# A change to a kernel

A Trainium2 kernel in raw Bass. Each change is traced through the code before it is run; then its result is given, and at the end why.

## The inputs

The reference program's inputs, by name, type and shape:

~~~text
x: float32 [4, 512, 512]
ctx_1024: float32 [4, 512, 256]
L0_attn_Wq: float32 [512, 512]
L0_attn_Wk: float32 [512, 512]
L0_attn_Wv: float32 [512, 512]
L0_attn_Wo: float32 [512, 512]
L0_attn_splat_positions: float32 [16, 8, 32]
L0_attn_splat_directions: float32 [16, 8, 32]
L0_attn_splat_log_scales: float32 [16, 8]
L0_attn_splat_log_amplitudes: float32 [16, 8]
L0_attn_directional_strength: float32 []
L0_attn_gsa_strength: float32 []
L0_xattn_in_proj_w: float32 [512, 256]
L0_xattn_conv_w: float32 [512, 4]
L0_xattn_conv_b: float32 [512]
L0_xattn_x_proj_w: float32 [48, 512]
L0_xattn_dt_proj_w: float32 [512, 16]
L0_xattn_dt_proj_b: float32 [512]
L0_xattn_A_log: float32 [512, 16]
L0_xattn_D: float32 [512]
L0_ffn_w_gate_up: float32 [4096, 512]
L0_ffn_w_proj: float32 [512, 2048]
~~~

## The kernel

This version passes the check below. Parts that the changes do not touch are left out, as marked.

~~~python
from contextlib import ExitStack
import concourse.bass as bass
from concourse import mybir
F32 = mybir.dt.float32
F32R = mybir.dt.float32r
BF16 = mybir.dt.bfloat16
F16 = mybir.dt.float16
ALU = mybir.AluOpType
ACT = mybir.ActivationFunctionType
AX_X = mybir.AxisListType.X
P = 128
B, S, H = 4, 512, 512
NH, D, NS = 16, 32, 8
DM, DI, DS, DR, DC = 256, 512, 16, 16, 4
HID = 4 * H
GS = 64
KT = H // P
KC = DM // P
NG = NH * D // P
HG = P // D
NT = HID // P
NQ = 3 * KT * P // GS
# ... lines 23 to 27 left out
F_RING = 3
def decoder_layer(nc, x, ctx_in, Wq, Wk, Wv, Wo, pos, dirs, log_scales, log_amps, dir_strength,
                  gsa_strength, in_proj, conv_w, conv_b, x_proj, dt_proj, dt_bias, A_log, D_skip,
                  w_gu, w_proj, out):
    with ExitStack() as stack:
        def sb(name, shape, dt=F32):
            return stack.enter_context(nc.sbuf_tensor(name, shape, dt))
        def sem(name):
            return stack.enter_context(nc.semaphore(name))
# ... lines 37 to 43 left out
        ps = stack.enter_context(nc.psum_tensor("ps", [P, 8, 512], F32))
        W = sb("W", [P, 4, KT, H])
        inT = sb("inT", [P, KC, DI])
        xpT = sb("xpT", [P, KT, P])
        dtT = sb("dtT", [P, DI])
        ident = sb("ident", [P, P])
        identb = sb("identb", [P, P], BF16)
# ... lines 51 to 60 left out
        POSSQ, NPD, NINV, AMP, DIRS, ONEMD, BL, ONEMB = range(8)
# ... lines 62 to 65 left out
        dA = sb("dA", [P, 2, 2, S])
        ST = sb("ST", [P, 2, 2, S])
# ... lines 68 to 70 left out
        X1 = sb("X1", [P, KT, H])
# ... lines 72 to 77 left out
        PT = sb("PT", [P, 2, HG, S])
        QKP = PT[:, 1, :, :].bitcast(F32R)
        U = PT[:, 0, :, :]
# ... lines 81 to 88 left out
        RD = sb("RD", [P, S])
        XD = sb("XD", [P, S])
        GU = sb("GU", [P, 2, KT, 2 * P], BF16)
        WP = sb("WP", [P, 2, H], F32R)
# ... lines 93 to 95 left out
        RS = sb("RS", [P, KT])
        KSUM = sb("KSUM", [P, 2])
        spare = sb("spare", [P, 1])
        s_par, s_const, s_consta, s_setup_pe = sem("s_par"), sem("s_const"), sem("s_consta"), sem("s_setup_pe")
# ... lines 100 to 108 stand in the diff
        s_gsa, s_dist, s_pj2, s_perp, s_gexp, s_gdir, s_aff = (sem(n) for n in (
            "s_gsa", "s_dist", "s_pj2", "s_perp", "s_gexp", "s_gdir", "s_aff"))
        s_kat, s_ka, s_kv, s_kvm, s_den, s_rden, s_num = (sem(n) for n in (
            "s_kat", "s_ka", "s_kv", "s_kvm", "s_den", "s_rden", "s_num"))
        s_lnd, s_wrd, s_lnden, s_qr0 = sem("s_lnd"), sem("s_wrd"), sem("s_lnden"), sem("s_qr0")
        s_stack = [sem(f"s_stack{i}") for i in range(2)]
        s_xs, s_mx, s_tm, s_br, s_brd = (sem(n) for n in ("s_xs", "s_mx", "s_tm", "s_br", "s_brd"))
        s_s, s_exp, s_pv, s_rd, s_nrm, s_at = (sem(n) for n in ("s_s", "s_exp", "s_pv", "s_rd", "s_nrm", "s_at"))
        s_op, s_r1, s_st, s_mv, s_ve, s_rs, s_lnx = (sem(n) for n in (
            "s_op", "s_r1", "s_st", "s_mv", "s_ve", "s_rs", "s_lnx"))
        s_z, s_gate, s_yt, s_r2, s_x2t, s_xh, s_xl = (sem(n) for n in (
            "s_z", "s_gate", "s_yt", "s_r2", "s_x2t", "s_xh", "s_xl"))
        s_gu = [sem(f"s_gu{i}") for i in range(2)]
        s_wp = [sem(f"s_wp{i}") for i in range(2)]
        s_gp, s_up, s_sg, s_h, s_hh, s_hl, s_sq, s_acc, s_dn = (sem(n) for n in (
            "s_gp", "s_up", "s_sg", "s_h", "s_hh", "s_hl", "s_sq", "s_acc", "s_dn"))
        s_rms, s_ms, s_inv, s_r3, s_out = (sem(n) for n in ("s_rms", "s_ms", "s_inv", "s_r3", "s_out"))
        s_cn, s_ct, s_ctc, s_ip, s_xp, s_cv, s_u = (sem(n) for n in (
            "s_cn", "s_ct", "s_ctc", "s_ip", "s_xp", "s_cv", "s_u"))
        s_xd, s_xdc, s_bcw, s_dt, s_abs, s_rel, s_spe, s_ln, s_dl, s_du, s_ya = (sem(n) for n in (
            "s_xd", "s_xdc", "s_bcw", "s_dt", "s_abs", "s_rel", "s_spe", "s_ln", "s_dl", "s_du", "s_ya"))
        s_bc = [sem(f"s_bc{i}") for i in range(2)]
        s_dA, s_dBu, s_scan, s_prod, s_yacc = (sem(n) for n in ("s_dA", "s_dBu", "s_scan", "s_prod", "s_yacc"))
        in_nat = XA[:, 0:2, :].rearrange("p a s -> p (a s)").rearrange("p (e d) -> p e d", d=DM)
        xp_nat = XA[:, 2, :]
        dt_nat = XA[:, 3, 0:KT * DR].rearrange("p (e r) -> p e r", r=DR)
        sp_pos, sp_dir, sp_tmp = (RD[:, 256 + i * D:256 + (i + 1) * D] for i in range(3))
# ... lines 136 to 165 stand in the diff
        early, late = all_halves[:HALVES_EARLY], all_halves[HALVES_EARLY:]
        EARLY_FROM = NT + 1 - HALVES_EARLY
        PROJ_PLACES = (*range(4, 13), 14)
        def tile_halves(t):
# ... lines 170 to 194 left out
        FILL_BANKS = (0, 2, 1, 0, 2, 1, 0, 1, 6, 7, 0, 1, 6, 7, 6, 7)
        GU_USES = NT // 2
        @block.sync
        def _(sp):
            def load_small():
# ... lines 200 to 215 left out
                ):
                    sp.dma_start(dst, src, allow_slow_non_contiguous=True).then_inc(s_par, 16)
                    n += 1
                assert n == N_PAR
            def load_x(b):
                since(sp, s_r1, KT * b)
                sp.dma_start(XIN[:, :, :], x[b].rearrange("(r p) c -> p r c", p=P)).then_inc(s_x, 16)
            def load_ctx(bb):
                since(sp, s_ct, KC * bb)
                sp.dma_start(CN[:, :, :], ctx_in[bb].rearrange("(r p) c -> p r c", p=P)).then_inc(s_cn, 16)
            def load_bc(bb, n):
                if type(bb) is not int or bb > 0 or n >= 2:
                    sp.wait_ge(s_prod, half(bb, n - 2, 1) + 1)
                sp.wait_ge(s_bcw, 16 * bb + 16)
                rows = bc_rows[bb].rearrange("(z n) s -> z n s", z=2)[:, n, :]
                sp.dma_start(BC[:, n % 2, :, :], rows.partition_broadcast(P)).then_inc(s_bc[n % 2], 16)
            def store_bc(bb):
                sp.wait_ge(s_xdc, bb + 1)
                sp.dma_start(bc_rows[bb], XD[DR:DR + 2 * DS, :]).then_inc(s_bcw, 16)
            def load_stack(b, j):
                i = j % 2
                if j >= 2:
                    sp.wait_ge(s_s, 2 * KT * NG * b + 2 * KT * (j - 1))
                else:
                    sp.wait_ge(s_part[j], 32 * KT * b + 64)
                for r, (zq, zk) in enumerate(((0, 0), (0, 1), (1, 0))):
                    for z, dst, part in ((0, QS[i], zq), (1, KS[i], zk)):
                        src = qk_parts[b, z, part, P * j:P * j + P, :].rearrange("(h p) s -> p h s", p=D)
                        sp.dma_start(dst[D * r:D * r + D, :, :].bitcast(F32), src).then_inc(s_stack[i], 16)
# ... lines 245 to 248 left out
            def attention_phase(b, last=False):
# ... lines 250 to 254 left out
                for u, (j, z) in enumerate(UNITS):
                    sp.wait_ge(s_hi, 2 * NG * b + u + 1)
                    sp.dma_start(qk_parts[b, z, 0, P * j:P * j + P, :], QKP[:, u % 2, :].bitcast(F32)).then_inc(s_part[u % 2], 16)
                    sp.wait_ge(s_lo, 2 * NG * b + u + 1)
                    sp.dma_start(qk_parts[b, z, 1, P * j:P * j + P, :], QKP[:, 2 + u % 2, :].bitcast(F32)).then_inc(s_part[u % 2], 16)
# ... lines 260 to 267 left out
            def ffn_phase(b, last):
                for t in range(NT):
                    if t >= 2:
                        sp.wait_ge(s_up, NT * b + t - 1)
                    sp.dma_start(GU[:, t % 2, :, :].rearrange("p k c -> p (k c)"), gu_tiles[t]).then_inc(s_gu[t % 2], 16)
                    if t >= 2:
                        sp.wait_ge(s_dn, NT * b + t - 1)
                    sp.dma_start(WP[:, t % 2, :].bitcast(F32), proj_tiles[t]).then_inc(s_wp[t % 2], 16)
# ... lines 276 to 281 left out
                        load_next_bc(b + 1, tile_halves(t))
                if not last:
                    load_next_bc(b + 1, tile_halves(NT))
                for rt in range(KT):
# ... lines 286 to 292 stand in the diff
                sp.dma_start(w[:, 2, :, :], w_proj.rearrange("(k p) c -> p k c", p=P)[:, :, bass.ds(t * P, P)]).then_inc(s_wt[a], 16)
            def store_weights(t):
                sp.wait_ge(s_wev, 2 * t + 1)
                sp.dma_start(gu_tiles[t], GUo[:, :]).then_inc(s_wst[0], 16)
                sp.wait_ge(s_wev, 2 * t + 2)
                sp.dma_start(proj_tiles[t], WPo.bitcast(F32)).then_inc(s_wst[1], 16)
# ... lines 299 to 302 left out
            for m, w in enumerate((Wq, Wk, Wv, Wo)):
                sp.dma_start(W[:, m, :, :], w.rearrange("(k p) n -> p k n", p=P)).then_inc(s_W, 16)
            sp.wait_ge(s_setup, SETUP_AMP)
            sp.dma_start(amp_bounce, lamp[0:NH, :]).then_inc(s_bounce, 16)
            sp.wait_ge(s_bounce, 16)
            sp.dma_start(par[:, AMP:AMP + 1], amp_bounce.rearrange("h (n o) -> (h n) o", o=1)).then_inc(s_bounce, 16)
            def weight_pair(i, last):
                for a in range(2):
                    t = 2 * i + a
                    if not last:
                        load_weights(t + 2, a)
                    if type(t) is not int or t > 0:
                        store_weights(t - 1)
            weight_pair(0, False)
# ... lines 317 to 328 left out
            for s in s_wst:
                sp.wait_ge(s, 16 * NT)
# ... lines 331 to 336 left out
            sp.wait_ge(s_out, 16 * KT * B)
        @block.gpsimd
        def _(pool):
            def dBu(bb, n, a):
# ... lines 341 to 345 left out
                nc.gpsimd.tensor_tensor(ST[:, a, :, :], DU[:, 2 * a:2 * a + 2, :],
                                        BC[:, n % 2, 0:1, :].broadcast_to((P, 2, S)), ALU.mult).then_inc(s_dBu, 1)
# ... lines 348 to 351 left out
            def add_y(bb, n, a):
# ... lines 353 to 359 left out
                nc.gpsimd.tensor_tensor(ya, ya, ST[:, a, :, :], ALU.add).then_inc(s_yacc, 1)
            def attention_phase(b):
# ... lines 362 to 368 left out
                def low_part(u):
# ... lines 370 to 372 left out
                    nc.gpsimd.tensor_tensor(QKP[:, 2 + u % 2, :], PT[:, 0, u % 2, :], QKP[:, u % 2, :].bitcast(F32),
                                            ALU.subtract).then_inc(s_lo, 1)
# ... lines 375 to 381 left out
                for z in range(2):
                    pool.wait_ge(s_dist, 2 * b + z + 1)
                    pool.wait_ge(s_pj2, 2 * b + z + 1)
                    nc.gpsimd.tensor_tensor(X1[:, 2 * z + 1, :], X1[:, 2 * z, :], X1[:, 2 * z + 1, :], ALU.subtract).then_inc(s_perp, 1)
# ... lines 386 to 391 left out
            def ffn_phase(b, last):
                rstd(b, 1)
                for t in range(NT):
# ... lines 395 to 400 left out
                    dst = RD[:, :] if t == 0 else SQ
# ... lines 402 to 405 left out
                    else:
                        nc.gpsimd.tensor_tensor(RD[:, :], RD[:, :], SQ, ALU.add).then_inc(s_acc, 1)
# ... lines 408 to 414 left out
            def link(ins):
                made[0] += 1
                ins.then_inc(s_pool, 1)
                pool.wait_ge(s_pool, made[0])
            for buf in (xpT[:, :, :], dtT[:, :], ident[:, :], ones_bd[:, :], pos_bd[:, :, :], dir_bd[:, :, :]):
                link(nc.gpsimd.memset(buf, 0.0))
# ... lines 421 to 426 stand in the diff
                link(nc.gpsimd.memset(ones_bd[D * h:D * h + D, NS * h:NS * h + NS], 1.0))
            link(nc.gpsimd.affine_select(out=ident[:, :], in_=ident[:, :], compare_op=ALU.not_equal, fill=1.0, base=0,
                                         pattern=[[-1, P]], channel_multiplier=1))
            link(nc.gpsimd.affine_select(out=head_mask[:, :, :], in_=head_mask[:, :, :], compare_op=ALU.is_ge, fill=0.0,
                                         base=0, pattern=[[-NS, NH], [0, D]], channel_multiplier=1))
# ... lines 432 to 456 stand in the diff
            with pool.Fori(1, B - 1) as b:
                attention_phase(b)
                ffn_phase(b, False)
            attention_phase(B - 1)
            ffn_phase(B - 1, True)
        @block.scalar
        def _(act):
            def exp_dA(bb, n, a):
                g = half(bb, n, a)
                act.wait_ge(s_dl, bb + 1)
                if type(bb) is not int or bb > 0 or n > 0:
                    act.wait_ge(s_scan, g - 1)
                for e in range(2):
                    last = nc.scalar.activation(dA[:, a, e, 1:S], DL[:, 2 * a + e, 1:S], ACT.Exp,
                                                scale=Aneg[:, 2 * a + e, n:n + 1])
                last.then_inc(s_dA, 1)
            def prep_context(bb):
                for k in range(KC):
                    act.wait_ge(s_ct, KC * bb + k + 1)
                    nc.scalar.copy(CT[:, k, :], ps[:, 4 + k, :]).then_inc(s_ctc, 1)
            def prep_in(bb, e):
                act.wait_ge(s_ip, KT * bb + e + 1)
                bank = ps[:, 4 + (2 + e) % 4, :]
                nc.scalar.copy(XP[:, e, :], bank).then_inc(s_xp, 1)
                nc.scalar.activation(U[:, e, :], bank, ACT.Identity, bias=chan[:, 0, e:e + 1],
                                     scale=convw[:, e, DC - 1:DC]).then_inc(s_xp, 1)
            def prep_u(bb, e):
                act.wait_ge(s_cv, 3 * KT * bb + 3 * (e + 1))
                nc.scalar.activation(U[:, e, :], U[:, e, :], ACT.Silu).then_inc(s_u, 1)
# ... lines 486 to 492 stand in the diff
                    since(act, s_dA, 2 * DS * bb)
                nc.scalar.activation(DL[:, e, :], dt_bank(bb, e), ACT.Abs, bias=chan[:, 1, e:e + 1]).then_inc(s_abs, 1)
            def softplus_exp(bb):
                act.wait_ge(s_abs, KT * bb + KT)
                nc.scalar.activation(DL[:, :, :], DL[:, :, :], ACT.Exp, scale=-1.0).then_inc(s_spe, 1)
# ... lines 498 to 500 left out
            def prep_skip(bb, e):
                act.wait_ge(s_u, KT * bb + e + 1)
                nc.scalar.activation(YA[:, e, :], U[:, e, :], ACT.Copy, scale=chan[:, 2, e:e + 1]).then_inc(s_ya, 1)
            def bias_row(b, j):
                act.wait_ge(s_tm, NG * b + j + 1)
                since(act, s_brd, 16 * NG * b + 16 * j)
# ... lines 507 to 509 left out
            def splat_exps(b):
                for z in range(2):
                    act.wait_ge(s_perp, 2 * b + z + 1)
                    nc.scalar.activation(X1[:, 2 * z, :], X1[:, 2 * z, :], ACT.Exp, scale=par[:, NINV:NINV + 1])
                    nc.scalar.activation(X1[:, 2 * z + 1, :], X1[:, 2 * z + 1, :], ACT.Exp,
                                         scale=par[:, NINV:NINV + 1]).then_inc(s_gexp, 1)
# ... lines 516 to 518 left out
            def inverse_start(b, j):
                act.wait_ge(s_pv, KT * NG * b + KT * (j + 1))
                nc.scalar.activation(RD[:, :], ps[:, 7, :], ACT.Ln).then_inc(s_lnd, 1)
                act.wait_ge(s_lnd, NG * b + j + 1)
                nc.scalar.activation(RD[:, :], RD[:, :], ACT.Exp, scale=-1.0).then_inc(s_rd, 1)
            def x_transposed(b):
                for r in range(KT):
                    act.wait_ge(s_fill, 4 * KT * b + r + 1)
                    nc.scalar.copy(XA[:, r, :], ps[:, FILL_BANKS[r], :]).then_inc(s_ev, 1)
            def attention_phase(b):
                first = type(b) is int and b == 0
                load_exp_ln()
                for r in range(2 * KT):
                    if r >= KT:
                        act.wait_ge(s_fill, 4 * KT * b + r + 1)
                        nc.scalar.copy(V[:, r - KT, :], ps[:, FILL_BANKS[r], :]).then_inc(s_ev, 1)
                    for n, a in fill_halves(r, first):
                        exp_dA(b, n, a)
                for u in range(2 * NG):
                    bank = ps[:, FILL_BANKS[2 * KT + u], :]
# ... lines 539 to 543 left out
                    nc.scalar.square(PT[:, 0, 2 + u % 2, :], bank).then_inc(s_q32, 1)
                    if u >= 2:
                        act.wait_ge(s_part[u % 2], 32 * KT * b + 32 * (u // 2))
                    nc.scalar.copy(QKP[:, u % 2, :], bank).then_inc(s_hi, 1)
# ... lines 548 to 557 left out
                for j in range(NG):
# ... lines 559 to 561 left out
                    if j == 1:
                        act.wait_ge(s_kat, b + 1)
                        nc.scalar.copy(QAK[:, 2, :], ps[:, 1, :]).then_inc(s_ka, 1)
                    for kt in range(KT):
# ... lines 566 to 569 left out
                        for p in range(2):
# ... lines 571 to 579 left out
                            nc.scalar.activation(PT[:, kt % 2, 2 * p:2 * p + 2, :], ps[:, 2 + 2 * p:4 + 2 * p, :],
                                                 ACT.Exp, scale=SCALE).then_inc(s_exp, 1)
                        if j == 0 and kt == 0:
                            splat_exps(b)
                        if j == NG - 1 and kt == 0:
                            act.wait_ge(s_den, b + 1)
                            nc.scalar.activation(X1[:, 2, :], ps[:, 0, :], ACT.Ln, bias=par[:, EPS:EPS + 1]).then_inc(s_lnden, 1)
                            act.wait_ge(s_lnden, b + 1)
                            nc.scalar.activation(X1[:, 2, :], X1[:, 2, :], ACT.Exp, scale=-1.0).then_inc(s_rden, 1)
# ... lines 589 to 591 left out
            def ffn_phase(b, last):
                if not last:
                    prep_context(b + 1)
                for i, r in enumerate(ROWS1):
                    act.wait_ge(s_lnx, 3 * KT * b + i + 1)
                    nc.scalar.activation(V[:, r, :], X1[:, r, :], ACT.Silu).then_inc(s_z, 1)
# ... lines 598 to 604 left out
                for t in range(NT + 1):
                    if t > 0:
# ... lines 607 to 609 left out
                        nc.scalar.copy(HL[:, (t - 1) % 2, :], HT[:, (t - 1) % 2, :]).then_inc(s_hh, 1)
                    if t < NT:
# ... lines 612 to 614 left out
                        nc.scalar.activation(SG[:, t % 2, :], ps[:, (2 * t) % F_RING, :], ACT.Silu).then_inc(s_sg, 1)
# ... lines 616 to 643 left out
            nc.scalar.activation(par[:, 9:10], par[:, 9:10], ACT.Exp, scale=-1.0)
            nc.scalar.activation(par[:, 10:11], par[:, 10:11], ACT.Exp, scale=-1.0).then_inc(s_setup_act, 1)
# ... lines 646 to 648 left out
            nc.scalar.activation(gsc[:, 4:6], gsc[:, 2:4], ACT.Sqrt).then_inc(s_setup_act, 1)
            act.wait_ge(s_setup_pe, 3)
            nc.scalar.copy(inT[:, 0, :], ps[:, 0, :])
            nc.scalar.copy(inT[:, 1, :], ps[:, 1, :])
# ... lines 653 to 685 stand in the diff
                prep_u(0, e)
            with act.Fori(3, NT // 2 - 3) as i:
                weight_pair(i, False)
            prep_xd(0)
            weight_pair(NT // 2 - 3, False)
            for e in range(KT):
                prep_abs(0, e)
            softplus_exp(0)
            softplus_ln(0)
            for e in range(KT):
# ... lines 696 to 702 stand in the diff
            with act.Fori(1, B - 1) as b:
                attention_phase(b)
                ffn_phase(b, False)
            attention_phase(B - 1)
            ffn_phase(B - 1, True)
        @block.vector
        def _(dve):
            def scan_half(bb, n, a):
# ... lines 711 to 715 left out
                nc.vector.tensor_tensor_scan(flat, dA[:, a, :, :].rearrange("p e s -> p (e s)"), flat, 0.0,
                                             ALU.mult, ALU.add).then_inc(s_scan, 1)
                dve.wait_ge(s_scan, g + 1)
                nc.vector.tensor_tensor(st, st, BC[:, n % 2, 1:2, :].broadcast_to((P, 2, S)), ALU.mult).then_inc(s_prod, 1)
            def add_y(bb, n, a):
# ... lines 721 to 726 left out
                nc.vector.tensor_tensor(ya, ya, st, ALU.add).then_inc(s_yacc, 1)
            def conv(bb, e):
                for k in range(DC - 2, -1, -1):
                    s = DC - 1 - k
                    n = 3 * KT * bb + 3 * e + s - 1
                    dve.wait_ge(s_xp, 2 * KT * bb + 2 * (e + 1))
                    since(dve, s_cv, n)
                    nc.vector.scalar_tensor_tensor(out=U[:, e, s:S], in0=XP[:, e, 0:S - s], scalar=convw[:, e, k:k + 1],
                                                   in1=U[:, e, s:S], op0=ALU.mult, op1=ALU.add).then_inc(s_cv, 1)
            def relu_dt(bb, e):
                dve.wait_ge(s_abs, KT * bb + e + 1)
                nc.vector.tensor_scalar(DU[:, e, :], dt_bank(bb, e), chan[:, 1, e:e + 1], 0.0, ALU.add, ALU.max).then_inc(s_rel, 1)
            def softplus_end(bb):
                dve.wait_ge(s_ln, bb + 1)
                dve.wait_ge(s_rel, KT * bb + KT)
                nc.vector.tensor_tensor(DL[:, :, :], DL[:, :, :], DU[:, :, :], ALU.add).then_inc(s_dl, 1)
                dve.wait_ge(s_dl, bb + 1)
                dve.wait_ge(s_u, KT * bb + KT)
                nc.vector.tensor_tensor(DU[:, :, :], DL[:, :, :], U, ALU.mult).then_inc(s_du, 1)
            def layernorm(b, k, add, split=None):
                base = 3 * KT * b + KT * k
                rows = ROWS1 if k == 0 else range(KT)
                for i in range(KT + 1):
                    if i < KT:
# ... lines 751 to 753 left out
                        nc.vector.bn_stats(BST[:, r, :], X1[:, r, :]).then_inc(s_st, 1)
# ... lines 755 to 758 left out
                        nc.vector.tensor_scalar(VE[:, r:r + 1], MV[:, r, 1:2], LN_EPS, None, ALU.add).then_inc(s_ve, 1)
                    if i > 0:
                        r = rows[i - 1]
                        dve.wait_ge(s_rs, base + i)
                        nc.vector.tensor_scalar(X1[:, r, :], X1[:, r, :], MV[:, r, 0:1], RS[:, r:r + 1],
                                                ALU.subtract, ALU.mult).then_inc(s_lnx, 1)
                    if i > 1 and split:
                        split(i - 2)
            def max_tiles(b, j, lo, hi):
                for i in range(lo, hi):
# ... lines 769 to 771 left out
                    nc.vector.tensor_reduce(MX[:, j % 2, qt, h:h + 1], ps[:, n % 2, :], AX_X, ALU.max).then_inc(s_mx, 1)
            def normalise(b, j):
# ... lines 774 to 776 left out
                nc.vector.scalar_tensor_tensor(out=vr, in0=ps[:, 6, :], scalar=par[:, NONEMB:NONEMB + 1],
                                               in1=RD[:, :], op0=ALU.mult, op1=ALU.mult).then_inc(s_nrm, 1)
                dve.wait_ge(s_nrm, NG * b + j + 1)
                nc.vector.scalar_tensor_tensor(out=XA[:, j, :], in0=dr, scalar=2.0, in1=vr,
                                               op0=ALU.subtract, op1=ALU.mult).then_inc(s_wrd, 1)
# ... lines 782 to 817 left out
            def attention_phase(b):
# ... lines 819 to 858 left out
                def add(r):
# ... lines 860 to 862 left out
            def ffn_phase(b, last):
# ... lines 864 to 880 left out
                for t in range(NT + 1):
                    if t > 0:
                        dve.wait_ge(s_hh, NT * b + t)
                        nc.vector.tensor_tensor(HL[:, 2 + (t - 1) % 2, :], HT[:, (t - 1) % 2, :],
                                                HL[:, (t - 1) % 2, :].bitcast(F32), ALU.subtract).then_inc(s_hl, 1)
# ... lines 886 to 906 left out
                nc.vector.tensor_scalar(VE[:, :], ps[:, 3, 0:KT], 1.0 / HID, RMS_EPS, ALU.mult, ALU.add).then_inc(s_ms, 1)
                dve.wait_ge(s_inv, b + 1)
                dve.wait_ge(s_dn, NT * (b + 1))
                def add_ffn(r):
                    nc.vector.scalar_tensor_tensor(out=X1[:, r, :], in0=ps[:, 4 + r, :], scalar=RS[:, r:r + 1],
                                                   in1=X1[:, r, :], op0=ALU.mult, op1=ALU.add).then_inc(s_r3, 1)
                layernorm(b, 2, add_ffn)
            chain = [0]
            def link(ins):
                chain[0] += 1
                ins.then_inc(s_setup, 1)
                dve.wait_ge(s_setup, chain[0])
# ... lines 919 to 939 left out
            link(nc.vector.reduce_sum(par[:, POSSQ:POSSQ + 1], sp_tmp, AX_X))
            link(nc.vector.tensor_tensor(sp_tmp, sp_pos, sp_dir, ALU.mult))
            link(nc.vector.reduce_sum(gsc[:, 6:7], sp_tmp, AX_X))
# ... lines 943 to 947 left out
            link(nc.vector.tensor_scalar(par[:, 9:11], par[:, 9:11], 1.0, None, ALU.add))
            link(nc.vector.reciprocal(par[:, 9:11], par[:, 9:11]))
            link(nc.vector.tensor_copy(par[:, DIRS:DIRS + 1], par[:, 9:10]))
            link(nc.vector.tensor_scalar(par[:, ONEMD:ONEMD + 1], par[:, 9:10], -1.0, 1.0, ALU.mult, ALU.add))
            link(nc.vector.tensor_scalar(par[:, BL:BL + 1], par[:, 10:11], 0.1, 0.05, ALU.mult, ALU.min))
            link(nc.vector.tensor_scalar(par[:, ONEMB:ONEMB + 1], par[:, BL:BL + 1], -1.0, 1.0, ALU.mult, ALU.add))
# ... lines 954 to 958 left out
            dve.wait_ge(s_setup_pe, 5)
            dve.wait_ge(s_const, 2)
            for h in range(HG):
                view = lambda bank: ps[0:D, bank, 0:P].rearrange("d (j h n) -> d j h n", j=NG, h=HG)[:, :, h, :]
# ... lines 963 to 990 stand in the diff
                conv(0, e)
            weight_pair(2, False)
            with dve.Fori(3, NT // 2 - 3) as i:
                weight_pair(i, False)
            weight_pair(NT // 2 - 3, False)
            for e in range(KT):
                relu_dt(0, e)
            weight_pair(NT // 2 - 2, False)
            softplus_end(0)
            weight_pair(NT // 2 - 1, True)
            attention_phase(0)
            ffn_phase(0, False)
            with dve.Fori(1, B - 1) as b:
# ... lines 1004 to 1008 left out
        def _(pe):
            mm = nc.tensor.matmul
            def prep_context(bb):
                pe.wait_ge(s_cn, 16 * bb + 16)
                for k in range(KC):
                    for r in range(KT):
                        last = nc.tensor.transpose(ps[:, 4 + k, r * P:(r + 1) * P], CN[:, r, k * P:(k + 1) * P], ident[:, :])
                    last.then_inc(s_ct, 1)
            def prep_in(bb, e):
                if e == 0:
                    pe.wait_ge(s_ctc, KC * bb + KC)
                for k in range(KC):
                    last = mm(ps[:, 4 + (2 + e) % 4, :], inT[:, k, e * P:(e + 1) * P], CT[:, k, :],
                              start=(k == 0), stop=(k == KC - 1))
                last.then_inc(s_ip, 1)
# ... lines 1024 to 1036 stand in the diff
                if lo == 0 and hi > 0:
                    pe.wait_ge(s_stack[i], 96 * (2 * b + j // 2 + 1))
                if lo == 0 and hi > 0 and j == 0:
                    pe.wait_ge(s_hi, 2 * NG * b + 4)
                for m in range(lo, hi):
# ... lines 1042 to 1045 left out
                    if j > 0 and m == 0:
                        since(pe, s_br, NG * b + j)
                    if j == 2 and m == 1:
                        pe.wait_ge(s_ka, b + 1)
                    mm(ps[:, n % 2, :], QS[i][0:3 * D, h, qt * P:(qt + 1) * P], KS[i][0:3 * D, h, :],
                       start=True, stop=True).then_inc(s_xs, 1)
            def transpose_max(b, j):
                pe.wait_ge(s_mx, 16 * NG * b + 16 * (j + 1))
                for qt in range(KT):
                    last = nc.tensor.transpose(ps[0:HG, 0, qt * P:(qt + 1) * P], MX[:, j % 2, qt, :], ident[:, :])
                last.then_inc(s_tm, 1)
            def values(b, j, kt, bank):
                if bank == 6:
# ... lines 1059 to 1067 left out
            def splat_products(b, pair):
                pe.wait_ge(s_q32, 2 * NG * b + 2 * pair + 2)
# ... lines 1070 to 1100 left out
            def attention_phase(b, last_batch=False):
                for r in range(KT, 4 * KT):
                    bank = ps[:, FILL_BANKS[r], :]
# ... lines 1104 to 1195 left out
            def ffn_phase(b, last_batch):
# ... lines 1197 to 1211 left out
                for t in range(NT + 1):
# ... lines 1213 to 1226 left out
                    if t == 1 and not last_batch:
                        pe.wait_ge(s_xp, 2 * KT * (b + 2))
# ... lines 1229 to 1232 left out
                    if not last_batch:
                        if t == 3:
                            prep_xd(b + 1)
                        if t in (4, 5):
                            prep_dt(b + 1, 2 * (t - 4) + 1)
                pe.wait_ge(s_acc, NT * (b + 1))
                if not last_batch:
                    pe.wait_ge(s_rel, KT * (b + 2))
                for r in range(KT):
                    last = mm(ps[:, 3, r:r + 1], RD[:, r * P:(r + 1) * P], ones[:, 0:1], start=True, stop=True)
# ... lines 1243 to 1245 left out
            for k in range(KC):
                for e in range(KT):
                    last = nc.tensor.transpose(ps[:, k, e * P:(e + 1) * P], in_nat[:, e, k * P:(k + 1) * P], ident[:, :])
            last.then_inc(s_setup_pe, 1)
            n_rows = DR + 2 * DS
            for e in range(KT):
                last = nc.tensor.transpose(ps[:, 2, e * P:e * P + n_rows], xp_nat[0:n_rows, e * P:(e + 1) * P], ident[0:n_rows, 0:n_rows])
            last.then_inc(s_setup_pe, 1)
            for e in range(KT):
                last = nc.tensor.transpose(ps[0:DR, 3, e * P:(e + 1) * P], dt_nat[:, e, :], ident[:, :])
            last.then_inc(s_setup_pe, 1)
            pe.wait_ge(s_setup, SETUP_SPLAT)
            nc.tensor.transpose(ps[0:D, 4, 0:P], sp_pos, ident[:, :]).then_inc(s_setup_pe, 1)
            nc.tensor.transpose(ps[0:D, 5, 0:P], sp_dir, ident[:, :]).then_inc(s_setup_pe, 1)
            pe.wait_ge(s_consta, 2)
# ... lines 1261 to 1288 stand in the diff
            pe.wait_ge(s_wev, 2 * NT)
            x_transposed(0)
            attention_phase(0)
            ffn_phase(0, False)
            with pe.Fori(1, B - 1) as b:
# ... lines 1294 to 1318 left out
~~~

## The check

Each version is built for the chip and then run in the instruction-level simulator with its race detector on. The run must end, and the outputs must be finite and agree with the reference within bounds. A version can fail by a data race, a semaphore race, a deadlock, NaN or inf, wrong values, a read of memory that it has not written, or a refusal by the build. The simulator fills memory that was never written with NaN and refuses most reads of bytes that still belong to an earlier tile.

## Change 1, to the kernel above

~~~diff
--- before.py
+++ after.py
@@ -100,9 +100,9 @@
         s_setup, s_setup_act, s_pool, s_W = sem("s_setup"), sem("s_setup_act"), sem("s_pool"), sem("s_W")
         s_bounce = sem("s_bounce")
         s_wt = [sem(f"s_wt{i}") for i in range(2)]
-        s_wabs, s_wsign, s_wb, s_wscale, s_wmask, s_wss, s_wq, s_wdiff = (sem(n) for n in (
-            "s_wabs", "s_wsign", "s_wb", "s_wscale", "s_wmask", "s_wss", "s_wq", "s_wdiff"))
-        s_qr, s_wtr, s_wev = sem("s_qr"), sem("s_wtr"), sem("s_wev")
+        s_wabs, s_wsign, s_wsum, s_wscale, s_wfloor, s_wdiff, s_wmask, s_wq, s_wval = (sem(n) for n in (
+            "s_wabs", "s_wsign", "s_wsum", "s_wscale", "s_wfloor", "s_wdiff", "s_wmask", "s_wq", "s_wval"))
+        s_wtr, s_wev = sem("s_wtr"), sem("s_wev")
         s_wst = [sem(f"s_wst{i}") for i in range(2)]
         s_x, s_fill, s_ev, s_q32, s_hi, s_lo = (sem(n) for n in ("s_x", "s_fill", "s_ev", "s_q32", "s_hi", "s_lo"))
         s_part = [sem(f"s_part{i}") for i in range(2)]
@@ -136,30 +136,25 @@
         lamp = RD[:, 352:352 + NS]
         gsc = RD[:, 360:376]
         wt = [buf[:, :, :, :].rearrange("p a e s -> p (a e s)")[:, 0:NQ * GS] for buf in (dA, ST)]
-        x1b = X1[:, :, :].rearrange("p k s -> p (k s)").bitcast(BF16)
         xab = XA[:, :, :].rearrange("p k s -> p (k s)").bitcast(BF16)
         QW = NQ * GS
-        wb = [x1b[:, i * QW:(i + 1) * QW] for i in range(2)]
         wab = [xab[:, i * QW:(i + 1) * QW] for i in range(2)]
         vb = V[:, :, :].rearrange("p k s -> p (k s)").bitcast(BF16)
         wsg = [vb[:, i * QW:(i + 1) * QW] for i in range(2)]
         qakb = QAK[:, :, :].rearrange("p k s -> p (k s)").bitcast(BF16)
-        wq_ = [qakb[:, i * QW:(i + 1) * QW] for i in range(2)]
-        wsum = [RD[:, 32 * i:32 * i + NQ] for i in range(2)]
-        wscb = [RD[:, 64 + 32 * i:96 + 32 * i].bitcast(BF16)[:, 0:NQ] for i in range(2)]
-        wth = [RD[:, 128 + 32 * i:128 + 32 * i + NQ] for i in range(2)]
+        wsc = [qakb[:, i * QW:(i + 1) * QW] for i in range(2)]
+        wdf = GU[:, :, :, :].rearrange("p i k c -> p (i k c)")[:, 0:QW]
+        group_ones = RD[:, 0:P // 2].bitcast(BF16)
         GUo = sb("GUo", [P, KT * 2 * P], BF16)
         WPo = KS[1][:, 0, :]
-        def groups(ap):
-            return ap.rearrange("p (g s) -> p g s", s=GS)
-        def wide(ap):
-            return ap.unsqueeze(2).broadcast_to((P, NQ, GS))
         def since(engine, semaphore, count):
             if type(count) is not int or count > 0:
                 engine.wait_ge(semaphore, count)
         block = stack.enter_context(nc.Block())
         def dt_bank(bb, e):
-            return ps[:, 4 + e if type(bb) is int and bb == 0 else F_RING, :]
+            return ps[:, 6 + e % 2 if type(bb) is int and bb == 0 else F_RING, :]
+        def xd_bank(bb):
+            return ps[:, 6 if type(bb) is int and bb == 0 else F_RING, :]
         def half(bb, n, a):
             return 2 * DS * bb + 2 * n + a
         all_halves = [(n, a) for n in range(DS) for a in range(2)]
@@ -286,7 +281,7 @@
                     sp.wait_ge(s_lnx, 3 * KT * b + 2 * KT + rt + 1)
                     sp.dma_start(out[b, rt * P:(rt + 1) * P, :], X1[:, rt, :]).then_inc(s_out, 16)
             def load_weights(t, a):
-                since(sp, s_wb, t - 1)
+                since(sp, s_wtr, 3 * (t - 1))
                 w = wt[a].rearrange("p (m k c) -> p m k c", m=3, k=KT)
                 for m in range(2):
                     sp.dma_start(wt[a][:, m * H:(m + 1) * H], w_gu[bass.ds(t * P + m * HID, P), :]).then_inc(s_wt[a], 16)
@@ -421,6 +416,9 @@
             link(nc.gpsimd.memset(ones[:, :], 1.0))
             link(nc.gpsimd.memset(head_mask[:, :, :], 1.0))
             link(nc.gpsimd.memset(mhalf[:, :], -0.5))
+            link(nc.gpsimd.memset(group_ones, 0.0))
+            for i in range(P // GS):
+                link(nc.gpsimd.memset(group_ones[GS * i:GS * i + GS, GS * i:GS * i + GS], 1.0))
             for i in range(2):
                 link(nc.gpsimd.memset(KS[i][3 * D:3 * D + 1, :, :].bitcast(F32), 1.0))
             for h in range(HG):
@@ -432,25 +430,7 @@
             nc.gpsimd.affine_select(out=head_mask[:, :, :], in_=head_mask[:, :, :], compare_op=ALU.is_ge, fill=0.0,
                                     base=NS - 1, pattern=[[NS, NH], [0, D]], channel_multiplier=-1).then_inc(s_const, 1)
             nc.gpsimd.tensor_copy(identb[:, :], ident[:, :]).then_inc(s_const, 1)
-            def scale_signs(t, a):
-                pool.wait_ge(s_wscale, 3 * t + 2)
-                pool.wait_ge(s_wsign, t + 1)
-                nc.gpsimd.tensor_tensor(groups(wsg[a]), groups(wsg[a]), wide(wscb[a]), ALU.mult).then_inc(s_wss, 1)
-            def weight_pair(i, last):
-                for a in range(2):
-                    t = 2 * i + a
-                    if a == 0 or not last:
-                        scale_signs(t + 1, 1 - a)
-                    pool.wait_ge(s_wdiff, t + 1)
-                    nc.gpsimd.tensor_tensor(wq_[a], wb[a], wq_[a], ALU.add).then_inc(s_qr, 1)
-            scale_signs(0, 0)
-            for i in range(3):
-                weight_pair(i, False)
-            with pool.Fori(3, NT // 2 - 3) as i:
-                weight_pair(i, False)
-            weight_pair(NT // 2 - 3, False)
-            weight_pair(NT // 2 - 2, False)
-            weight_pair(NT // 2 - 1, True)
+            pool.wait_ge(s_wtr, 3 * NT)
             nc.gpsimd.memset(dA[:, :, :, 0:1], 0.0)
             attention_phase(0)
             ffn_phase(0, False)
@@ -486,7 +466,7 @@
             def prep_xd(bb):
                 act.wait_ge(s_xd, bb + 1)
                 since(act, s_bcw, 16 * bb)
-                nc.scalar.copy(XD[:, :], ps[:, F_RING, :]).then_inc(s_xdc, 1)
+                nc.scalar.copy(XD[:, :], xd_bank(bb)).then_inc(s_xdc, 1)
             def prep_abs(bb, e):
                 act.wait_ge(s_dt, KT * bb + e + 1)
                 if e == 0 and (type(bb) is not int or bb > 0):
@@ -653,33 +633,34 @@
             act.wait_ge(s_const, 2)
             nc.scalar.copy(xpT[:, :, 0:DR + 2 * DS], ps[:, 2, :].rearrange("p (k c) -> p k c", k=KT)[:, :, 0:DR + 2 * DS])
             nc.scalar.copy(dtT[0:DR, :], ps[0:DR, 3, :]).then_inc(s_consta, 1)
-            def round_weights(t, a, pair):
-                act.wait_ge(s_wt[a], 48 * pair + 48)
-                since(act, s_wmask, t - 1)
-                nc.scalar.activation(wab[a], wt[a], ACT.Abs).then_inc(s_wabs, 1)
-                since(act, s_wq, t - 1)
-                nc.scalar.sign(wsg[a], wt[a]).then_inc(s_wsign, 1)
-                since(act, s_qr, t - 1)
-                nc.scalar.copy(wb[a], wt[a]).then_inc(s_wb, 1)
-            def weights_out(t, a):
-                act.wait_ge(s_wtr, t + 1)
-                since(act, s_wst[0], 16 * t)
-                src = ps[:, a, :].bitcast(BF16).rearrange("p (m k c) -> p k m c", m=2, k=KT)
-                nc.scalar.copy(GUo[:, :].rearrange("p (k m c) -> p k m c", m=2, k=KT), src).then_inc(s_wev, 1)
-                since(act, s_wst[1], 16 * t)
-                nc.scalar.copy(WPo, ps[:, 2, :].bitcast(BF16)[:, 0:H]).then_inc(s_wev, 1)
+            def weight_unit(t, a, u):
+                act.wait_ge(s_wtr, 3 * t + u + 1)
+                if u == 0:
+                    since(act, s_wev, 2 * (t - 1))
+                if u < 2:
+                    view = lambda buf: buf[a][:, 0:2 * H].rearrange("p (k m c) -> p m k c", m=2, k=KT)[:, u]
+                else:
+                    view = lambda buf: buf[a][:, 2 * H:3 * H].rearrange("p (k c) -> p k c", k=KT)
+                bank = ps[:, u, :].rearrange("p (k c) -> p k c", k=KT)
+                nc.scalar.activation(view(wab), bank, ACT.Abs).then_inc(s_wabs, 1)
+                nc.scalar.sign(view(wsg), bank).then_inc(s_wsign, 1)
+            def group_scales(t, a):
+                act.wait_ge(s_wsum, t + 1)
+                nc.scalar.activation(wsc[a], ps[:, 3:6, :].rearrange("p k s -> p (k s)"), ACT.Copy,
+                                     scale=1.0 / GS).then_inc(s_wscale, 1)
             def weight_pair(i, last):
                 for a in range(2):
                     t = 2 * i + a
+                    weight_unit(t, a, 1)
+                    weight_unit(t, a, 2)
                     if a == 0 or not last:
-                        round_weights(t + 1, 1 - a, i + a)
-                    if type(t) is not int or t > 0:
-                        weights_out(t - 1, 1 - a)
-            round_weights(0, 0, 0)
+                        weight_unit(t + 1, 1 - a, 0)
+                    group_scales(t, a)
             prep_context(0)
-            weight_pair(0, False)
             for e in range(KT):
                 prep_in(0, e)
+            weight_unit(0, 0, 0)
+            weight_pair(0, False)
             weight_pair(1, False)
             weight_pair(2, False)
             for e in range(KT):
@@ -696,7 +677,6 @@
                 prep_skip(0, e)
             weight_pair(NT // 2 - 2, False)
             weight_pair(NT // 2 - 1, True)
-            weights_out(NT - 1, 1)
             x_transposed(0)
             attention_phase(0)
             ffn_phase(0, False)
@@ -963,28 +943,28 @@
                 nc.vector.tensor_scalar(pos_bd[D * h:D * h + D, :, NS * h:NS * h + NS], view(4), -2.0, None, ALU.mult)
                 last = nc.vector.tensor_copy(dir_bd[D * h:D * h + D, :, NS * h:NS * h + NS], view(5))
             last.then_inc(s_consta, 1)
-            def group_scales(t, a):
-                dve.wait_ge(s_wabs, t + 1)
-                nc.vector.tensor_reduce(wsum[a], groups(wab[a]), AX_X, ALU.add).then_inc(s_wscale, 1)
-                dve.wait_ge(s_wscale, 3 * t + 1)
-                nc.vector.tensor_scalar(wscb[a], wsum[a], 1.0 / GS, 1e-8, ALU.mult, ALU.max).then_inc(s_wscale, 1)
-                dve.wait_ge(s_wscale, 3 * t + 2)
-                nc.vector.tensor_scalar(wth[a], wscb[a], 0.5 + 2.0 ** -9, None, ALU.mult).then_inc(s_wscale, 1)
+            def weight_tile(t, a):
+                dve.wait_ge(s_wscale, t + 1)
+                nc.vector.tensor_scalar(wsc[a], wsc[a], 1e-8, None, ALU.max).then_inc(s_wfloor, 1)
+                dve.wait_ge(s_wfloor, t + 1)
+                dve.wait_ge(s_wabs, 3 * t + 3)
+                nc.vector.tensor_tensor(wdf, wsc[a], wab[a], ALU.subtract).then_inc(s_wdiff, 1)
+                dve.wait_ge(s_wdiff, t + 1)
+                nc.vector.tensor_tensor(wsc[a], wdf, wab[a], ALU.is_lt).then_inc(s_wmask, 1)
+                dve.wait_ge(s_wmask, t + 1)
+                dve.wait_ge(s_wsum, t + 1)
+                nc.vector.tensor_tensor(wab[a], wab[a], wdf, ALU.add).then_inc(s_wval, 1)
+                dve.wait_ge(s_wsign, 3 * t + 3)
+                nc.vector.tensor_tensor(wsg[a], wsg[a], wsc[a], ALU.mult).then_inc(s_wq, 1)
+                dve.wait_ge(s_wval, t + 1)
+                dve.wait_ge(s_wq, t + 1)
+                since(dve, s_wst[0], 16 * t)
+                nc.vector.tensor_tensor(GUo[:, :], wab[a][:, 0:2 * H], wsg[a][:, 0:2 * H], ALU.mult).then_inc(s_wev, 1)
+                since(dve, s_wst[1], 16 * t)
+                nc.vector.tensor_tensor(WPo, wab[a][:, 2 * H:3 * H], wsg[a][:, 2 * H:3 * H], ALU.mult).then_inc(s_wev, 1)
             def weight_pair(i, last):
                 for a in range(2):
-                    t = 2 * i + a
-                    if a == 0 or not last:
-                        group_scales(t + 1, 1 - a)
-                    since(dve, s_wtr, t - 1)
-                    dve.wait_ge(s_wscale, 3 * t + 3)
-                    nc.vector.tensor_tensor(groups(wq_[a]), groups(wab[a]), wide(wth[a]), ALU.is_gt).then_inc(s_wmask, 1)
-                    dve.wait_ge(s_wmask, t + 1)
-                    dve.wait_ge(s_wss, t + 1)
-                    nc.vector.tensor_tensor(wq_[a], wq_[a], wsg[a], ALU.mult).then_inc(s_wq, 1)
-                    dve.wait_ge(s_wq, t + 1)
-                    dve.wait_ge(s_wb, t + 1)
-                    nc.vector.tensor_tensor(wq_[a], wq_[a], wb[a], ALU.subtract).then_inc(s_wdiff, 1)
-            group_scales(0, 0)
+                    weight_tile(2 * i + a, a)
             weight_pair(0, False)
             weight_pair(1, False)
             for e in range(KT):
@@ -1024,13 +1004,16 @@
             def prep_xd(bb):
                 pe.wait_ge(s_u, KT * bb + KT)
                 for e in range(KT):
-                    last = mm(ps[:, F_RING, :], xpT[:, e, :], U[:, e, :], start=(e == 0), stop=(e == KT - 1))
+                    last = mm(xd_bank(bb), xpT[:, e, :], U[:, e, :], start=(e == 0), stop=(e == KT - 1))
                 last.then_inc(s_xd, 1)
             def prep_dt(bb, e):
                 pe.wait_ge(s_xdc, bb + 1)
                 if type(bb) is not int or bb > 0:
                     pe.wait_ge(s_abs, KT * bb + e)
                     pe.wait_ge(s_rel, KT * bb + e)
+                elif e >= 2:
+                    pe.wait_ge(s_abs, e - 1)
+                    pe.wait_ge(s_rel, e - 1)
                 mm(dt_bank(bb, e), dtT[:, e * P:(e + 1) * P], XD[:, :], start=True, stop=True).then_inc(s_dt, 1)
             def max_scores(b, j, lo, hi):
                 i = j % 2
@@ -1261,28 +1244,41 @@
             prep_context(0)
             for e in range(KT):
                 prep_in(0, e)
+            def weight_unit(t, a, pair, u):
+                if u == 0:
+                    pe.wait_ge(s_wt[a], 48 * pair + 48)
+                since(pe, s_wsign, 3 * t + u - 2)
+                for k in range(KT):
+                    last = nc.tensor.transpose(ps[:, u, k * P:(k + 1) * P], wt[a][:, u * H + k * P:u * H + (k + 1) * P],
+                                               ident[:, :])
+                last.then_inc(s_wtr, 1)
+            def group_sums(t, a):
+                pe.wait_ge(s_wabs, 3 * t + 3)
+                since(pe, s_wscale, t)
+                for n in range(3):
+                    last = mm(ps[:, 3 + n, :], group_ones, wab[a][:, n * H:(n + 1) * H], start=True, stop=True)
+                last.then_inc(s_wsum, 1)
             def weight_pair(i, last):
                 for a in range(2):
                     t = 2 * i + a
-                    pe.wait_ge(s_qr, t + 1)
-                    since(pe, s_wev, 2 * t)
-                    gu_ps = ps[:, a, :].bitcast(BF16)
-                    pj_ps = ps[:, 2, :].bitcast(BF16)
-                    for c in range(2 * KT):
-                        nc.tensor.transpose(gu_ps[:, c * P:(c + 1) * P], wq_[a][:, c * P:(c + 1) * P], identb[:, :])
-                    for c in range(KT):
-                        last = nc.tensor.transpose(pj_ps[:, c * P:(c + 1) * P],
-                                                   wq_[a][:, (2 * KT + c) * P:(2 * KT + c + 1) * P], identb[:, :])
-                    last.then_inc(s_wtr, 1)
+                    weight_unit(t, a, i, 1)
+                    weight_unit(t, a, i, 2)
+                    if a == 0 or not last:
+                        weight_unit(t + 1, 1 - a, i + a, 0)
+                    group_sums(t, a)
+            weight_unit(0, 0, 0, 0)
+            pe.wait_ge(s_xp, 2 * KT)
             weight_pair(0, False)
             weight_pair(1, False)
             weight_pair(2, False)
             prep_xd(0)
             with pe.Fori(3, NT // 2 - 3) as i:
                 weight_pair(i, False)
-            for e in range(KT):
+            for e in range(2):
                 prep_dt(0, e)
             weight_pair(NT // 2 - 3, False)
+            for e in range(2, KT):
+                prep_dt(0, e)
             weight_pair(NT // 2 - 2, False)
             weight_pair(NT // 2 - 1, True)
             pe.wait_ge(s_W, 64)
~~~

### Trace

1. The diff, hunk by hunk.
- Semaphores: `s_wb`, `s_wss`, `s_qr` go; `s_wsum`, `s_wfloor`, `s_wval` come.
- Views: `wb`, `wq_`, `wsum`, `wscb`, `wth` go; `wsc` (QAK), `wdf` (GU) and `group_ones` (RD columns 0:64 as bf16) come. `dt_bank(0, e)` becomes bank 6+e%2, `xd_bank(0)` bank 6.
- SP: `load_weights` waits on `s_wtr` 3*(t-1).
- Pool: block-diagonal memsets of `group_ones`; the weight loop becomes one wait on `s_wtr` 3*NT.
- Scalar: `weight_unit` (banks 0-2 to `wab`, `wsg`) and `group_scales` (banks 3-5 to `wsc`); `prep_in` moves ahead of the weights.
- Vector: `weight_tile` does the rest and writes `GUo`, `WPo`.
- PE: fp32 transposes of `wt`, group sums by matmul, a changed `prep_xd`/`prep_dt` schedule.

2. Sizes. NQ = 3*4*128/64 = 24, QW = 1536, NT = 16. `wdf` takes 1536 of GU's 2*4*256 = 2048 bf16. `wt` takes 1536 of 2048 fp32. `wab` takes 3072 of 4096 bf16 in XA. `group_ones` is 64 fp32 words, or 128 bf16. `sp_pos` starts at RD column 256, `lamp` at 352, so the printed views do not meet. No tensor is added.

3. Layout. Groups of 64 used to run along the free axis. Does the sum over partitions cover the same elements? `wt[a][:, u*H + k*P:...]` holds 128 columns of a row block; transposed, the column index is the partition, so ones blocks at 0:64 and 64:128 sum the same groups. For `w_proj`, `w[:, 2, k, :]` holds rows k*P+p and columns t*P+c, so partition c is again the group axis. The scalar view `(k m c) -> p m k c`, index u, gives [128,4,128], in the order of the old `GUo` copy. Unit 2 lands at k*P+p, the order `WPo` had. All three agree.

4. Arithmetic. Old: mask is |w| > scale*(0.5+2^-9), value w + (q - w) in bf16. New: `wdf` = bf16(scale-|w|), mask `wdf < wab`. Can the masks differ? Rounding cannot carry the difference across scale/2, itself a bf16 value, so the test is |w| > scale/2. With 8-bit significands the next ratio above one half is at least 0.5*(1+1/255) = 0.50196, and 0.5+2^-9 = 0.501953, so both select the same set. The value |w|+`wdf`, signed, is the old rounding mirrored; masked elements give 0, as -w + w did. The sums are fp32 in PSUM with another order, a last-bit effect at most. The floor 1e-8 comes after bf16 rounding instead of before, and max commutes with rounding.

5. Operands. The transposes are fp32 in, fp32 PSUM out, with fp32 `ident`. The sums are bf16 by bf16 to one 512-column fp32 bank each, `start=True, stop=True`. The Trainium skill limits one matmul output to one bank, and each `ps[:, 3 + n, :]` is exactly one. ScalarE and VectorE write only SBUF here; Pool touches no PSUM.

6. Who writes `group_ones` before the first matmul? Pool memsets through `link`, waiting on each. `s_const` comes later on Pool; `act.wait_ge(s_const, 2)` precedes the `dtT` copy that increments `s_consta`; `pe.wait_ge(s_consta, 2)` precedes the weights. Ordered. The next printed writer of RD, `inverse_start`, waits on `s_pv`, which PE issues long after.

7. PE and scalar counts. PE order: u0(0), then u1(t), u2(t), u0(t+1), sums(t). `s_wtr`: 1, 2, 3, 4..., so unit (t,u) is number 3t+u+1, as the scalar wait has it. Bank reuse: `since(pe, s_wsign, 3 * t + u - 2)` is unit (t-1,u); for (1,0) that is 1, for (15,2) it is 45. Sign follows Abs on one FIFO queue. Sums(t) wait for `s_wabs` 3t+3 and `s_wscale` t, the previous scales read out. The last pair skips u0(16), and the final `s_wtr` is 48 = 3*NT.

8. DMA into `wt`. Loading t overwrites t-2, whose last transpose is 3(t-2)+3 = 3(t-1): matches. u0(t+1) passes pair i+a: t=0 gives tile 1, pair 0; t=1 gives tile 2, pair 1, 96 on `s_wt[0]`. Correct.

9. Buffer reuse. Scalar u0(t) waits on `s_wev` 2(t-1), both outputs of t-2, which follow every read of `wab`, `wsg` and `wsc` of that parity. `wab` over `in_nat` and `xp_nat`: the transposes out of these precede the `s_wtr` scalar waits for. In `weight_tile`, `wsc` is floored in place, read by the subtract, and overwritten by the mask only after `s_wdiff`. `wab` is overwritten after `s_wmask` and `s_wsum`, so PE has read it. `wdf` is single: its last reader increments `s_wval`, waited on before the outputs, hence before the next tile's subtract. `GUo` and `WPo` wait on `s_wst` 16t.

10. Could the pipeline stop? SP at t issues load(t+2), needing `s_wtr` 3t+3, then store(t-1). Scalar at u0(t+1) needs tile t-1 finished: `group_scales(t-1)` came earlier on its queue, and store(t-2) needs `s_wtr` 3t, already met. At t=15 nothing further is required. No cycle.

11. Banks 4-7 at the start. Sums write 4 and 5, which `prep_in` e=2,3 used; `pe.wait_ge(s_xp, 2 * KT)` is 8, both scalar reads of all four. Scalar runs `prep_in` before any weight unit, so this wait is met.

12. `prep_xd` and `prep_dt`. `prep_xd(0)` writes bank 6 after `s_u`. `prep_dt(0,0)` reuses it after `s_xdc`; e=1 takes bank 7. e=2 waits for `s_abs` 1 and `s_rel` 1, e=3 for 2 and 2. Vector's read waits for `s_abs` e+1, so scalar and vector never share a bank. Order: PE does e=0,1, pair 5, e=2,3; scalar does `prep_xd`, pair 5, abs; vector does pair 5, relu. Scalar's pair 5 ends with scales(11), which PE supplies before blocking at e=2; vector then reaches relu(0). It advances.

13. Leaving setup. Pool's dA memset and ST writes follow `s_wtr` 48. Scalar's `exp_dA` follows its own wait for 48. PE waits `s_wev` 32, which covers XA, V and banks 0-5. GU loads follow `s_wst` 16*NT, which follows the last `wdf` read. `WPo` covers the ones row of KS[1], as it did before the change.

14. Weighing. No fault was found. The riskiest new access is `wdf` in GU beside the in-place chain on `wsc` and `wab`; `dve.wait_ge(s_wval, t + 1)` and the `s_wsum` wait close it. What remains is unseen lines aliasing GU or RD, or counting `s_pool`. The forecast is that it should pass.

Verdict before the run: it passes the check (chance of passing: 85 in 100).

### Result

The version passed the check. It also gave the right result on a Trainium2 chip.

## Why change 1 passed

A near version failed with a data race:

~~~text
RaceCondition: Single-core race (core 0)
WRITE(ST) without proper synchronization with prior op READ(ST) which is PE instruction #265, but this WRITE is only synchronized with PE instructions through #256.
Prior Instruction I-7342 :  PE Matmult wait:S[s_wsign]>=43 out=[dt.float32@ps_set:[[4096, 128], [1, 128]]] in=[dt.float32@ident_set:[[128, 128], [1, 128]], dt.float32@ST_set:[[2048, 128], [1, 128]]] start_tensor_calc=True stop_tensor_calc=True is_transpose=True tile_size=(128, 128) tile_position=(0, 0) 
[cut]
~~~

From that version to this one:

~~~diff
--- before.py
+++ after.py
@@ -431,4 +431,6 @@
                                     base=NS - 1, pattern=[[NS, NH], [0, D]], channel_multiplier=-1).then_inc(s_const, 1)
             nc.gpsimd.tensor_copy(identb[:, :], ident[:, :]).then_inc(s_const, 1)
+            pool.wait_ge(s_wtr, 3 * NT)
+            nc.gpsimd.memset(dA[:, :, :, 0:1], 0.0)
             attention_phase(0)
             ffn_phase(0, False)
~~~

The deciding point is the handover of `ST` from weight staging to attention. `wt` maps tile 15 to `ST`, and PE transposes read it there. Pool's `dBu` later overwrites `ST`. `pool.wait_ge(s_wtr, 3 * NT)` makes Pool wait for 48, the increment on the last transpose of unit (15, 2). The Trainium skill has matmuls complete in program order, so 48 covers every PE read of `wt`. Scalar's `exp_dA` is held by scalar's own wait for 48 in `weight_unit`.

The near version lacked that wait and the following `dA` memset. Its message names a PE transpose of `ST` waiting `s_wsign` >= 43: 3t+u-2 = 43 gives t=15, u=0. The writer is not named; it is likely Pool's `dBu`. PE was ordered only through #256. That fits sums(13), which vector must see before `softplus_end(0)`: eight transposes of tile 14 follow, then the ninth instruction, #265. The path from `s_du` to `dBu` is in left-out lines, so this is likely.

The rule, from the message: a write must be ordered after the earlier read. In the kernel before the change, Pool's own weight loop ordered this by waiting on every tile's `s_wdiff`. Without the memset, `dA` column 0 would also keep staged data in three of its four places (the fourth, flat index 1536, lies just past the 1536 staged words); the effect of this alone is not run.

The trace in hindsight. The forecast was right. Step 13 decided it: "Pool's dA memset and ST writes follow `s_wtr` 48", the very line the near version lacks. Step 14 instead ranked `wdf` in GU as the riskiest access; the near run points to `ST`. The recounts hold: 48 = 3*16, `s_wsign` 45 for (15, 2), `s_wev` 32, `s_xp` 8. Step 14's doubt about aliases of GU or RD rested on left-out lines; the simulator pass and the right result on the chip settle it for this version.

To carry over. When a change removes an engine's loop over staged buffers, check that this engine still waits for the last reader on the other engines before it reuses those buffers, counting the final tile's semaphore value.
